# A change to a kernel

A Trainium2 kernel in raw Bass. Each change is traced through the code before it is run; then its result is given, and at the end why.

## The inputs

The reference program's inputs, by name, type and shape:

~~~text
x: float32 [4, 512, 512]
ctx_2048: float32 [4, 512, 512]
mask_BxS2_bk0: bool [4, 512]
L0_attn_in_proj_w: float32 [2320, 512]
L0_attn_out_proj_w: float32 [512, 1024]
L0_attn_D: float32 [16]
L0_attn_dt_bias: float32 [16]
L0_attn_A_log: float32 [16]
L0_attn_bnorm_w: float32 [128]
L0_attn_cnorm_w: float32 [128]
L0_attn_ln_w: float32 [512]
L0_attn_ln_b: float32 [512]
L0_ffn_W_r: float32 [512, 1]
L0_ffn_b_r: float32 [1]
L0_ffn_W1: float32 [512, 2048]
L0_ffn_b1: float32 [2048]
L0_ffn_W2: float32 [2048, 512]
L0_ffn_b2: float32 [512]
L0_ffn_position_ids: int32 [4, 1024]
L0_ffn_cache_position: int32 [1024]
L1_attn_weight_qkv: float32 [768, 512]
L1_attn_weight_proj: float32 [512, 512]
L1_ffn_w1: float32 [1408, 512]
L1_ffn_w2: float32 [512, 1408]
L1_ffn_w3: float32 [1408, 512]
~~~

## The kernel

This version passes the check below. Parts that the changes do not touch are left out, as marked.

~~~python
from contextlib import ExitStack
import numpy as np
import concourse.bass as bass
from concourse import mybir
F32 = mybir.dt.float32
F32R = mybir.dt.float32r
BF16 = mybir.dt.bfloat16
F8 = mybir.dt.float8e4
U32 = mybir.dt.uint32
U8 = mybir.dt.uint8
ALU = mybir.AluOpType
ACT = mybir.ActivationFunctionType
AX = mybir.AxisListType
SIZE = {F32: 4, F32R: 4, BF16: 2, U8: 1, F8: 1}
P = 128
BATCH, SEQ, D = 4, 512, 512
NT = BATCH * SEQ // P
TPB = SEQ // P
KD = D // P
EPS = 1e-5
DI, DS, NH, HD = 1024, 128, 16, 64
# ... lines 22 to 31 left out
QKV = AKV * AGS
SCALE = float(D) ** -0.5
ASCALE = float(AHD) ** -0.5
HID = 1408
KH = HID // P
ABS, QUARTERS = 8, 4
MAGIC = 1.5 * 2.0 ** 23
FP8_MAX = 448.0
HANDED_ON = {"squared": ("bc_squared", NT), "d_mean": ("bc_turned", NT), "e_mean": ("bcT_ready", NT),
             "f_mean": ("pair_done", NT), "e_centred": ("cb_ready", NT), "e_back": ("xs_ready", 2 * NT), "f_centred": ("sums_done", NT),
# ... lines 42 to 48 stand in the diff
    def __init__(self, engine, sig):
        self.engine, self.sig, self.seen = engine, sig, {}
    def wait_ge(self, name, count):
        if self.seen.get(name, 0) < count:
            self.engine.wait_ge(self.sig(name), count + HANDED_ON.get(name, (name, 0))[1])
            self.seen[name] = count
# ... lines 55 to 60 left out
class Banks:
    def __init__(self, banks, held):
        self.banks, self.held, self.now = banks, held, 0.0
        self.free = dict.fromkeys(range(len(banks)), 0.0)
        self.of, self.let_go = {}, {}
    def claim(self, w, key, name, count):
        at = min(self.free, key=self.free.get)
        if at in self.let_go:
            w.wait_ge(*self.let_go[at])
        self.let_go[at] = (name, count)
        self.of[key] = self.banks[at]
        long, after = self.held[key[0]]
        self.now += long
        self.free[at] = self.now + after
        return self.banks[at]
    def use(self, some):
        self.free = dict.fromkeys(some, self.now)
class Region:
    def __init__(self, nc, start, end):
        self.nc, self.at, self.end = nc, start, end
    def room(self, shape, dt):
        size = SIZE[dt]
        for extent in shape[1:]:
            size *= extent
        return -(-size // 32) * 32
    def one(self, name, shape, dt=F32):
        at, self.at = self.at, self.at + self.room(shape, dt)
        assert self.at <= self.end, (name, self.at, self.end)
        return self.nc.alloc_sbuf_tensor_at(name, list(shape), dt, offset=at)
    def ring(self, name, count, shape, dt=F32):
        return [self.one(f"{name}_{n}", shape, dt) for n in range(count)]
def decoder_kernel(nc, x_in, ctx_in, ctxT_in, mask_in, win_in, wout_in, d_in, dtb_in, alog_in, bw_in, cw_in,
                   lnw_in, lnb_in, wr_in, br_in, w1_in, b1_in, w2_in, b2_in, wqkv_in, wproj_in,
                   f1_in, f2_in, f3_in, out):
    with ExitStack() as top:
        signals = {}
        def sig(name):
            name = HANDED_ON.get(name, (name, 0))[0]
            if name not in signals:
                signals[name] = top.enter_context(nc.semaphore(name))
            return signals[name]
# ... lines 102 to 108 stand in the diff
        top_end = nc.sbuf_usable_end // 32 * 32
        fixed = Region(nc, -(-nc.sbuf_base // 32) * 32, top_end)
        x = fixed.ring("x", NT, [P, D])
# ... lines 112 to 114 left out
        ph = Region(nc, fixed.at, top_end)
# ... lines 116 to 162 left out
        def order_of(m):
            b, c = divmod(m, TPB)
# ... lines 165 to 170 stand in the diff
        place_end = rt.at
        b1, b2 = rt.one("b1", [P, KF]), rt.one("b2", [P, D])
        spare_end = rt.at
# ... lines 174 to 183 stand in the diff
        rt.at += 2 * KD * HID
        fs, abs_sum = rt.one("fs", [P, 12]), rt.one("abs_sum", [P, 8])
        chunks_start = top_end - 2 * WCHUNKS * D * SIZE[F32]
        chunk_place = Region(nc, chunks_start, top_end)
        wchunk = [chunk_place.ring(f"wchunk{m}", WCHUNKS, [P, D]) for m in range(2)]
# ... lines 189 to 195 stand in the diff
        before = ph.one("before", [P, P])
        count = ph.one("count", [P, SLOTS])
        tops = ph.one("tops", [P, BATCH])
# ... lines 199 to 214 stand in the diff
        wqkv_start = ph.at
        wqkv = ph.one("wqkv", [P, KD, QKV])
        wqkv_end = ph.at
        absd = ph.one("absd", [P, KD * HID // ABS])
        stages = [first_stage, stage, stage]
        blk_place = Region(nc, blk_start, wqkv_start)
        blk = blk_place.ring("blk", BATCH, [P, D])
        blk_end = blk_place.at
        wqkv_hi = Region(nc, fixed.at, place_start).one("wqkv_hi", [P, KD, QKV], F32R)
        wqkv_lo = Region(nc, wqkv_start, wqkv_end).one("wqkv_lo", [P, KD, QKV], F32R)
        late = [Region(nc, place_start, place_end), Region(nc, blk_start, blk_end)]
        half_start = wqkv_start - KD * HID * SIZE[F32] // 2
        after_ternary = [Region(nc, half_start, wqkv_start)]
        work = [Region(nc, fixed.at + KD * QKV * SIZE[F32R], place_start), Region(nc, place_end, spare_end),
# ... lines 229 to 248 left out
        at = spread("at", 1, [P, 3, BATCH * AH])[0]
# ... lines 250 to 291 left out
        def tensor_program(e):
            w = Waits(e, sig)
            def product(bank, pairs, start=True, stop=True):
                for n, (a, b) in enumerate(pairs):
                    made = e.matmul(bank, a, b, start=start and n == 0, stop=stop and n == len(pairs) - 1)
                return made
            def thrice(a_hi, a_lo, b_hi, b_lo):
                return [(a_hi, b_hi), (a_hi, b_lo), (a_lo, b_hi)]
# ... lines 300 to 308 left out
            def project(i, n):
# ... lines 310 to 314 left out
                w.wait_ge("uT_lo", i + 1)
# ... lines 316 to 354 left out
            def y_product(m, n):
                bank = banks.claim(w, ("y", m, n), "y_added", 2 * m + n + 1)
                w.wait_ge("xs_ready", 2 * m + 2)
                for j in range(NH // 2):
                    h = n * NH // 2 + j
                    w.wait_ge("w_ready", NG * m + h // HG + 1)
# ... lines 361 to 372 left out
            def turn_y(k, n):
                bank = banks.claim(w, ("yT", k, n), "yT_lo", 2 * k + n + 1)
                w.wait_ge("y_gated", 2 * k + n + 1)
                turn(bank, y[k % 2][:, n * 512:(n + 1) * 512], 4, ident).then_inc(sig("y_turned"), 1)
# ... lines 377 to 390 left out
            for i in range(1, NT + 2):
# ... lines 392 to 426 left out
                if old:
                    mix_out(k)
# ... lines 429 to 457 stand in the diff
                    return
                bank = banks.claim(w, ("limits", b), "scale_step", 3 * b + 1)
# ... lines 460 to 462 left out
            def spread_tops(n):
                b, c = divmod(n, TPB)
# ... lines 465 to 469 left out
            def spread_weights(n):
                b, c = divmod(n, TPB)
# ... lines 472 to 505 left out
            for n in range(NT + 7):
                t0, t1, t2, t3, t4, t5, t6, t7 = (n - lag if 0 <= n - lag < NT else None for lag in range(8))
# ... lines 508 to 529 left out
            def ffn_up(f):
# ... lines 531 to 535 left out
                for k in range(KD):
                    cols = slice(k * P, (k + 1) * P)
                    pairs += thrice(hi[:, cols], lo[:, cols], gathered_hi[:, k, :], gathered_lo[:, k, :])
                product(bank[:], pairs).then_inc(sig("up_done"), 1)
            def ffn_down(f):
                w.wait_ge("hT_lo", f + 1)
                w.wait_ge("half_lo_1", f + 1)
                for b in range(BATCH):
                    slots = slice(b * SLOTS, (b + 1) * SLOTS)
                    made = product(accs[b][:], thrice(hT_hi[f % 2][:, slots], hT_lo[f % 2][:, slots],
                                                      half_hi[1][f % 2][:], half_lo[1][f % 2][:]),
                                   start=f == 0, stop=f == KF - 1)
                made.then_inc(sig("down_done"), 1)
            def ternary_total(n):
                bank = banks.claim(w, ("total", n), "total_kept", n + 1)
                w.wait_ge("abs_summed", ABS * (n + 1))
# ... lines 552 to 562 stand in the diff
                bank = banks.claim(w, ("scatter", n), "x_routed", n + 1)
                w.wait_ge("blk_ready", b + 1)
# ... lines 565 to 575 stand in the diff
                    cols = slice(h * QKV // 2, (h + 1) * QKV // 2)
                    pairs = []
                    for k in range(KD):
                        tile = slice(k * P, (k + 1) * P)
                        pairs += thrice(d_uT_hi[:, tile], d_uT_lo[:, tile], wqkv_hi[:, k, cols], wqkv_lo[:, k, cols])
                    product(bank[:, 0:QKV // 2], pairs).then_inc(sig("qkv_done"), 1)
            def turn_o(n):
                bank = banks.claim(w, ("o", n), "oT_lo", n + 1)
                w.wait_ge(*o_whole[n])
                turn(bank, o[n % 2], KD, ident).then_inc(sig("o_turned"), 1)
            def attend_out(n):
                bank = banks.claim(w, ("attended", n), "x_attended", n + 1)
# ... lines 588 to 593 left out
                product(bank[:], pairs).then_inc(sig("attended"), 1)
# ... lines 595 to 598 left out
            def e_product(n):
# ... lines 600 to 602 left out
                w.wait_ge("q_step", 8 * BATCH)
                product(bank[:], [(eT[:, k * P:(k + 1) * P], wq[:, i // TPB, k, :]) for k in range(KD)]).then_inc(
# ... lines 605 to 615 left out
            def f_down(n):
                bank = banks.claim(w, ("down", n), "x_done", n + 1)
                w.wait_ge("hq_turned", 16 * n + 16)
                product(bank[:], [(hqT[n % 2][:, k * P:(k + 1) * P], f2[:, k, :]) for k in range(KH)]).then_inc(
                    sig("f_done"), 1)
            banks.use(range(8))
            for n in range(NT + 15):
                t0, t1, t2, t3, t4, t5, t6, t7, t8, t9, t10, t11, t12, t13, t14, t15 = behind(n, 16)
# ... lines 624 to 642 left out
        def vector_program(e):
            w, own = Waits(e, sig), Steps()
            def a_stats(g):
                b, first, end = groups[g]
                if g:
                    w.wait_ge(f"x_loaded_{b}", 64 - 16 * first)
# ... lines 649 to 657 left out
            def normal(i):
                b, c = divmod(i, TPB)
                w.wait_ge("stat_step", 10 * group_of(i) + 10)
                if i:
                    w.wait_ge("uT_lo", i)
                e.tensor_scalar(un[:], x[i][:], a_mv[b % 2][:, c, 0:1], a_rs[b % 2][:, 2, c:c + 1],
                                ALU.subtract, ALU.mult).then_inc(sig("u_ready"), 1)
# ... lines 665 to 672 left out
            def low_uT(i):
                w.wait_ge("uT_hi", i + 1)
                e.tensor_tensor(a_uT_lo[i % 2][:].rearrange("p k n -> p (k n)"), un[:],
                                a_uT_hi[i % 2][:].bitcast(F32).rearrange("p k n -> p (k n)"),
                                ALU.subtract).then_inc(sig("uT_lo"), 1)
            def low_piece(n):
                w.wait_ge("win_hi", n + 1)
                hi, lo, _, _ = todo[n]
                e.tensor_tensor(lo, piece_view(n), hi.bitcast(F32), ALU.subtract).then_inc(sig("win_lo"), 1)
# ... lines 682 to 693 left out
            def scale_bc(i):
                bank = banks.of["proj0", i, 0]
                w.wait_ge("bc_rms", 2 * i + 2)
# ... lines 697 to 726 left out
            def weigh_pair(m, q):
                G = NG * m + q
                w.wait_ge("decay_exp", G + 1)
                w.wait_ge("cb_ready", m + 1)
                e.tensor_tensor(wgt[q][:], wgt[q][:], cb[:].unsqueeze(1).broadcast_to([P, HG, P]),
                                ALU.mult).then_inc(sig("w_ready"), 1)
            def scale_off(m, n):
# ... lines 734 to 736 left out
                half = NH // 2
# ... lines 738 to 741 left out
                e.tensor_tensor(by_head(off[:]), by_head(banks.of["off", m, n][:]),
                                heads(ex[m % 2][:, 0, :], n * half, (n + 1) * half), ALU.mult).then_inc(
                    sig("off_scaled"), 1)
            def gate_y(m, n):
                cols = slice(n * 512, (n + 1) * 512)
# ... lines 747 to 752 left out
                e.tensor_tensor(part, part, banks.of["y", m, n][:], ALU.add).then_inc(sig("y_added"), 1)
                w.wait_ge("z_ready", 2 * m + 2)
                w.wait_ge("y_added", 2 * m + n + 1)
                e.tensor_tensor(part, part, zs[m % 2][:, cols], ALU.mult).then_inc(sig("y_gated"), 1)
            def gate_z(i, n):
                part = zs[i % 2][:, n * 512:(n + 1) * 512]
                w.wait_ge("z_tanh", 2 * i + n + 1)
# ... lines 760 to 785 left out
            def low_yT(k, n):
                cols = slice(n * 512, (n + 1) * 512)
                w.wait_ge("yT_hi", 2 * k + n + 1)
                e.tensor_tensor(yT_lo[:, cols], banks.of["yT", k, n][:], yT_hi[:, cols].bitcast(F32),
                                ALU.subtract).then_inc(sig("yT_lo"), 1)
            def add_mixed(k):
                w.wait_ge("x_scaled", k + 1)
# ... lines 793 to 798 stand in the diff
            scale_un(0)
            low_uT(0)
# ... lines 801 to 818 left out
            for i in range(1, NT + 2):
# ... lines 820 to 862 left out
                if new:
                    spread_hi(i, 0)
# ... lines 865 to 870 stand in the diff
                    add_state(m)
            dotted = []
            def to_fp8(val, tmp, done, n):
# ... lines 874 to 883 left out
                e.tensor_tensor(val, val, tmp, ALU.subtract).then_inc(sig(done), 1)
            def mask_scores(i):
# ... lines 886 to 889 left out
                w.wait_ge("scored", i + 1)
                e.tensor_tensor_reduce(sc[i % 3][:], banks.of["scores", i][:], hide[b % 2][:], 1.0, -3e38, ALU.add,
                                       ALU.max, s[:, 0:1]).then_inc(sig("masked"), 1)
# ... lines 893 to 902 left out
            def add_recalled(i):
                w.wait_ge("sm_step", 2 * i + 2)
                w.wait_ge("recalled", i + 1)
                if i >= 2:
                    w.wait_ge("v_mean", i - 1)
                e.scalar_tensor_tensor(out=x[i][:], in0=banks.of["read", i][:], scalar=sm[i % 3][:, 5:6], in1=x[i][:],
                                       op0=ALU.mult, op1=ALU.add, accum_out=c_mv[i % 2][:, 0:1]).then_inc(
                    sig("x_recalled"), 1)
# ... lines 911 to 966 left out
            def low_gathered(n):
# ... lines 968 to 972 left out
                e.tensor_tensor(gathered_lo[:, :, slots], banks.of["rows", b][:].rearrange("p (k s) -> p k s", k=KD),
                                gathered_hi[:, :, slots].bitcast(F32), ALU.subtract).then_inc(sig("gathered_lo"), 1)
            def memory_limits(n):
# ... lines 976 to 979 left out
                w.wait_ge(f"ctxT_loaded_{b}", 16)
# ... lines 981 to 1002 left out
            def memory_magic(b, n):
                part = wq[:, b].rearrange("p k n -> p (k n)")[:, n * 2 * SEQ:(n + 1) * 2 * SEQ]
                w.wait_ge("q_step", 4 * (2 * b + n) + 1)
# ... lines 1006 to 1009 left out
                    sig("fp8_magic"), 1)
            def quantise(n, half):
# ... lines 1012 to 1017 stand in the diff
                e.tensor_tensor(half_lo[m][f % 2][:], wchunk[m][f % WCHUNKS][:], half_hi[m][f % 2][:].bitcast(F32),
                                ALU.subtract).then_inc(sig(f"half_lo_{m}"), 1)
            def ternary_scale(n):
                w.wait_ge("totalled", n + 1)
                e.tensor_reduce(fs[:, 4 * n + 3:4 * n + 4], banks.of["total", n][:, 0:ABS], AX.X, ALU.add).then_inc(
                    sig("total_kept"), 1)
                w.wait_ge("total_kept", n + 1)
                e.tensor_scalar(fs[:, 4 * n + 1:4 * n + 2], fs[:, 4 * n + 3:4 * n + 4], 1.0 / (D * HID), EPS,
                                ALU.mult, ALU.max).then_inc(sig("vector_step"), 1)
                w.wait_ge("vector_step", own.next())
                e.reciprocal(fs[:, 4 * n + 2:4 * n + 3], fs[:, 4 * n + 1:4 * n + 2]).then_inc(sig("vector_step"), 1)
                w.wait_ge("vector_step", own.next())
            def ternary_part(n, q):
                cols = slice(q * KD * HID // QUARTERS, (q + 1) * KD * HID // QUARTERS)
# ... lines 1032 to 1041 left out
                e.tensor_scalar(dst, part, MAGIC, None, ALU.subtract, saturate=False).then_inc(sig("ternary"), 1)
            for n in range(NT + 7):
                t0, t1, t2, t3, t4, t5, t6, t7 = (n - lag if 0 <= n - lag < NT else None for lag in range(8))
                if t0 is not None:
                    memory_limits(t0)
# ... lines 1047 to 1053 stand in the diff
                    invert_sum(t1)
                if t4 is not None:
                    pick_slots(t4)
# ... lines 1057 to 1061 left out
                if t3 is not None:
                    select(t3)
                if n == NT + 4:
                    low_half(0, 1)
                if t1 is not None:
# ... lines 1067 to 1075 left out
            def low_h(f):
                w.wait_ge("hT_hi", f + 1)
                e.tensor_tensor(hT_lo[f % 2][:], c_h[f % 2][:], hT_hi[f % 2][:].bitcast(F32),
                                ALU.subtract).then_inc(sig("hT_lo"), 1)
            def low_qkv(n):
                cols = slice(n * KD // 2, (n + 1) * KD // 2)
                w.wait_ge("wqkv_hi", n + 1)
                e.tensor_tensor(wqkv_lo[:, cols, :], wqkv[:, cols, :], wqkv_hi[:, cols, :].bitcast(F32),
                                ALU.subtract).then_inc(sig("wqkv_lo"), 1)
            for f in range(KF):
                low_h(f)
                if f + 1 < KF:
                    low_half(1, f + 1)
                if f + 2 < KF:
# ... lines 1090 to 1098 stand in the diff
            w.wait_ge("down_done", KF)
            for b in range(BATCH):
# ... lines 1101 to 1103 left out
            def add_routed(n):
                i = order[n]
                b, c = divmod(i, TPB)
# ... lines 1107 to 1111 left out
            def low_du(n):
                w.wait_ge("uT_hi", 2 * NT + n + 1)
                e.tensor_tensor(d_uT_lo[:], banks.of["du", n][:], d_uT_hi[:].bitcast(F32), ALU.subtract).then_inc(
# ... lines 1115 to 1121 left out
            def attend_softmax(n):
# ... lines 1123 to 1136 left out
                e.tensor_tensor(by_key(low), by_key(raw), top_.unsqueeze(1).broadcast_to([P, s + 1, AH]),
                                ALU.subtract).then_inc(sig("at_step"), 1)
# ... lines 1139 to 1160 left out
            def low_oT(n):
                w.wait_ge("oT_ready", n + 1)
                e.tensor_tensor(oT_lo[:], banks.of["o", n][:], oT_hi[:].bitcast(F32), ALU.subtract).then_inc(
# ... lines 1164 to 1208 left out
            def f_quantise(n):
# ... lines 1210 to 1214 left out
                e.tensor_scalar(fq[:], fu[:], MAGIC, 127.0, ALU.subtract, ALU.min).then_inc(
# ... lines 1216 to 1230 left out
            def h_quantise(n):
# ... lines 1232 to 1234 left out
                e.tensor_scalar(hq[:], f_h[n % 2][:], MAGIC, 127.0, ALU.subtract, ALU.min).then_inc(
# ... lines 1236 to 1244 left out
            for n in range(NT + 15):
                t0, t1, t2, t3, t4, t5, t6, t7, t8, t9, t10, t11, t12, t13, t14, t15 = behind(n, 16)
# ... lines 1247 to 1288 left out
        def scalar_program(e):
# ... lines 1290 to 1299 left out
            def high_uT(i):
# ... lines 1301 to 1303 left out
                e.activation(a_uT_hi[i % 2][:].rearrange("p k n -> p (k n)"), un[:], ACT.Copy).then_inc(sig("uT_hi"), 1)
# ... lines 1305 to 1315 left out
            def log_dt(i):
                raw, lg = dt[i % 2][:, 0, :], dt[i % 2][:, 1, :]
                w.wait_ge("dt_step", 6 * i + 1)
                e.activation(lg, raw, ACT.Abs).then_inc(sig("dt_log"), 1)
                w.wait_ge("dt_log", 3 * i + 1)
                e.activation(lg, lg, ACT.Exp, scale=-1.0).then_inc(sig("dt_log"), 1)
                w.wait_ge("dt_log", 3 * i + 2)
                e.activation(lg, lg, ACT.Ln, bias=1.0).then_inc(sig("dt_log"), 1)
            def keep_xs(i, n):
# ... lines 1325 to 1329 left out
                e.activation(xs[i % 2][:, n * 512:(n + 1) * 512], banks.of["proj_x", i, 1 + n][:], ACT.Copy).then_inc(
                    sig("xs_ready"), 1)
            def tanh_z(i, n):
                w.wait_ge("projected", 5 * i + 4 + n)
                if i >= 2:
                    w.wait_ge("y_gated", 2 * (i - 2) + 2)
                e.activation(zs[i % 2][:, n * 512:(n + 1) * 512], banks.of["proj_z", i, 3 + n][:], ACT.Tanh,
                             scale=0.5).then_inc(sig("z_tanh"), 1)
# ... lines 1338 to 1354 left out
            def high_yT(k, n):
                w.wait_ge("y_turned", 2 * k + n + 1)
# ... lines 1357 to 1360 left out
                e.activation(yT_hi[:, n * 512:(n + 1) * 512], banks.of["yT", k, n][:], ACT.Copy).then_inc(
# ... lines 1362 to 1427 left out
            def normal_u(i):
# ... lines 1429 to 1432 left out
                e.activation(b_u[i % 2][:], x[i][:], ACT.Identity, bias=mv[:, 4:5], scale=mv[:, 3:4]).then_inc(
                    sig("u_ready"), 1)
            def normal_v(i):
                b, c = divmod(i, TPB)
# ... lines 1437 to 1440 left out
                             scale=route[b][:, 1, c:c + 1]).then_inc(sig("v_ready"), 1)
            def keep_uT(i):
# ... lines 1443 to 1449 stand in the diff
                e.activation(sc[i % 3][:], sc[i % 3][:], ACT.Exp, bias=s[:, 1:2], scale=SCALE,
                             accum_out=s[:, 3:4]).then_inc(sig("exped"), 1)
            def keep_pT(i):
# ... lines 1453 to 1459 stand in the diff
                    return
                w.wait_ge("route_turn", 4 * b + 1)
                if b:
                    w.wait_ge("route_step", 7 * (b - 1) + 1)
                e.activation(wrow[:], banks.of["row", b][:], ACT.Copy).then_inc(sig("route_kept"), 1)
            def high_gathered(n):
                b, c = divmod(n, TPB)
# ... lines 1467 to 1469 left out
                e.activation(gathered_hi[:, :, b * SLOTS:(b + 1) * SLOTS],
                             banks.of["rows", b][:].rearrange("p (k s) -> p k s", k=KD), ACT.Copy).then_inc(
                    sig("route_kept"), 1)
            def keep_place(n):
# ... lines 1474 to 1477 left out
                e.activation(place[b][:], banks.of["place", b][:], ACT.Copy).then_inc(sig("route_kept"), 1)
            def high_half(m, f):
# ... lines 1480 to 1482 left out
                else:
                    w.wait_ge("recalled", NT)
                e.activation(half_hi[m][f % 2][:], wchunk[m][f % WCHUNKS][:], ACT.Copy).then_inc(
                    sig(f"half_hi_{m}"), 1)
            def sum_abs(n, part):
                cols = slice(part * KD * HID // ABS, (part + 1) * KD * HID // ABS)
                w.wait_ge(f"stage_loaded_{part // (ABS // 2)}", 16 * (n + 1))
                if n:
                    w.wait_ge("totalled", n)
                    w.wait_ge("abs_summed", ABS * n + part)
                elif part:
# ... lines 1494 to 1508 stand in the diff
                    high_half(1, 0)
# ... lines 1510 to 1518 stand in the diff
                if t5 is not None:
                    keep_row(t5)
# ... lines 1521 to 1526 left out
                if t0 is not None:
                    normal_u(t0)
# ... lines 1529 to 1537 left out
            def keep_x(i):
                b, c = divmod(i, TPB)
# ... lines 1540 to 1544 left out
            for f in range(KF):
                gelu(f)
                if f + 1 < KF:
                    high_half(1, f + 1)
# ... lines 1549 to 1555 stand in the diff
            w.wait_ge("w_loaded", 16)
            w.wait_ge("up_done", KF)
            for n in range(2):
                cols = slice(n * KD // 2, (n + 1) * KD // 2)
                e.activation(wqkv_hi[:, cols, :], wqkv[:, cols, :], ACT.Copy).then_inc(sig("wqkv_hi"), 1)
            def high_du(n):
# ... lines 1562 to 1564 left out
                e.activation(d_uT_hi[:], banks.of["du", n][:], ACT.Copy).then_inc(sig("uT_hi"), 1)
            def keep_qkv(n, h):
# ... lines 1567 to 1570 left out
                e.activation(qkv[n % 6][:, h * QKV // 2:(h + 1) * QKV // 2],
                             banks.of["qkv", n, h][:, 0:QKV // 2], ACT.Copy).then_inc(sig("qkv_ready"), 1)
# ... lines 1573 to 1576 left out
            def high_oT(n):
                w.wait_ge("o_turned", n + 1)
                w.wait_ge("attended", n)
                e.activation(oT_hi[:], banks.of["o", n][:], ACT.Copy).then_inc(sig("oT_ready"), 1)
            def keep_eT(n):
                w.wait_ge("eu_turned", n + 1)
                w.wait_ge("crossed", n)
                e.activation(eT[:], banks.of["eu", n][:], ACT.Copy).then_inc(sig("eT_ready"), 1)
# ... lines 1585 to 1632 left out
            def f_round(n):
                w.wait_ge("f_scale", n + 1)
                e.activation(fu[:], fu[:], ACT.Copy, bias=MAGIC, scale=fm[n % 12][:, 3:4]).then_inc(
                    sig("f_rounded"), 1)
            def h_round(n):
                w.wait_ge("h_scale", n + 1)
                e.activation(f_h[n % 2][:], f_h[n % 2][:], ACT.Copy, bias=MAGIC, scale=fm[n % 12][:, 9:10]).then_inc(
# ... lines 1640 to 1642 left out
            w.wait_ge("q_step", 8 * BATCH)
            w.wait_ge("w_loaded", 32)
            e.activation(wproj_hi[:], wproj[:], ACT.Copy).then_inc(sig("wproj_hi"), 1)
            for n in range(NT + 15):
                t0, t1, t2, t3, t4, t5, t6, t7, t8, t9, t10, t11, t12, t13, t14, t15 = behind(n, 16)
# ... lines 1648 to 1683 left out
        def gpsimd_program(e):
# ... lines 1685 to 1690 left out
            def stats(g):
                b, first, end = groups[g]
                r1, r2, rr, gain, shift, tmp = (a_rs[b % 2][:, n, first:end] for n in range(6))
                mean, var = a_mv[b % 2][:, first:end, 0], a_mv[b % 2][:, first:end, 1]
                half, n = mhalf[:, 0:end - first], 10 * g
# ... lines 1696 to 1719 left out
                e.tensor_scalar(s[:, 0:2], s[:, 0:2], 1.0 / DS, EPS, ALU.mult, ALU.add).then_inc(sig("bc_rms"), 1)
                w.wait_ge("bc_rms", 2 * i + 1)
                e.tensor_tensor(s[:, 2:4], s[:, 0:2], mhalf[:, 0:2], ALU.pow).then_inc(sig("bc_rms"), 1)
# ... lines 1723 to 1758 left out
            def add_off(m, n):
# ... lines 1760 to 1762 left out
                cols = slice(n * 512, (n + 1) * 512)
# ... lines 1764 to 1862 left out
                e.tensor_tensor(view, view, scale, ALU.mult).then_inc(sig("q_step"), 1)
# ... lines 1864 to 1867 left out
                e.tensor_tensor(half_memory(b, n), half_memory(b, n), qtmp[:], ALU.add).then_inc(sig("q_step"), 1)
# ... lines 1869 to 1875 left out
                e.tensor_tensor(view, view, scale, ALU.mult).then_inc(sig("q_step"), 1)
# ... lines 1877 to 1884 left out
            for n in range(NT + 7):
                t0, t1, t2, t3, t4, t5, t6, t7 = (n - lag if 0 <= n - lag < NT else None for lag in range(8))
# ... lines 1887 to 1990 left out
            e.tensor_tensor(wproj_lo[:], wproj[:], wproj_hi[:].bitcast(F32), ALU.subtract).then_inc(sig("wproj_lo"), 1)
            for n in range(NT + 15):
                t0, t1, t2, t3, t4, t5, t6, t7, t8, t9, t10, t11, t12, t13, t14, t15 = behind(n, 16)
# ... lines 1994 to 2020 left out
        def sync_program(e):
# ... lines 2022 to 2025 left out
            def load_piece(n):
                if rounds[n]:
                    w.wait_ge("win_lo", lands[:n].index(lands[n]) + 1)
                e.dma_start(piece_view(n), todo[n][2]).then_inc(sig(f"land_{lands[n]}"), 16)
            def load_memory(b):
                if b < in_win:
                    w.wait_ge("projected", len(cuts) * NT)
                else:
                    w.wait_ge("x_mixed", NT)
                e.dma_start(wq[:, b], ctxT_in[b]).then_inc(sig(f"ctxT_loaded_{b}"), 16)
                w.wait_ge("x_mixed", NT)
                if b >= 2:
                    w.wait_ge("hidden", b - 1)
                e.dma_start(mk[b % 2][:], mask_in[b:b + 1, :].broadcast_to([P, SEQ])).then_inc(
                    sig(f"mask_loaded_{b % 2}"), 16)
                if b >= 2:
                    w.wait_ge("recalled", TPB * (b - 1))
                e.dma_start(ctx[b % 2][:], ctx_in[b]).then_inc(sig(f"ctx_loaded_{b % 2}"), 16)
            def load_chunk(f):
                for m, src in enumerate((w1_in, w2_in)):
                    if f >= WCHUNKS:
                        w.wait_ge(f"half_lo_{m}", f - WCHUNKS + 1)
                    e.dma_start(wchunk[m][f % WCHUNKS][:], src[:, f, :]).then_inc(
# ... lines 2049 to 2054 stand in the diff
                    w.wait_ge("ternary", QUARTERS + (half + 1) * QUARTERS // 2)
                e.dma_start(stages[n][:, cols], (f1_in, f3_in, f2_in)[n][:, cols]).then_inc(
                    sig(f"stage_loaded_{half}"), 16)
            e.dma_start(x[0][:], x_in[0]).then_inc(sig("x_first"), 16)
            load_piece(0)
# ... lines 2060 to 2075 left out
            load_memory(0)
            e.dma_start(wr[:], wr_in.broadcast_to([P, D])).then_inc(sig("small_loaded"), 16)
            e.dma_start(br[:], br_in.broadcast_to([P, 1])).then_inc(sig("small_loaded"), 16)
            load_memory(1)
            e.dma_start(b1[:], b1_in).then_inc(sig("small_loaded"), 16)
# ... lines 2081 to 2090 stand in the diff
                    load_stage(1, 0)
                    load_stage(1, 1)
# ... lines 2093 to 2112 left out
            for n in range(NT + 15):
                t0, t1, t2, t3, t4, t5, t6, t7, t8, t9, t10, t11, t12, t13, t14, t15 = behind(n, 16)
# ... lines 2115 to 2127 left out
def kernel(**inputs):
    import concourse.bacc as bacc
    from concourse.bass_utils import run_bass_kernel_spmd as run
    def turned(a, tiles):
# ... lines 2132 to 2135 left out
    ctx = g["ctx_2048"]
# ... lines 2137 to 2173 left out
~~~

## The check

Each version is built for the chip and then run in the instruction-level simulator with its race detector on. The run must end, and the outputs must be finite and agree with the reference within bounds. A version can fail by a data race, a semaphore race, a deadlock, NaN or inf, wrong values, a read of memory that it has not written, or a refusal by the build. The simulator fills memory that was never written with NaN and refuses most reads of bytes that still belong to an earlier tile.

## Change 1, to the kernel above

~~~diff
--- before.py
+++ after.py
@@ -42,7 +42,9 @@
              "f_scale": ("ex_ready", NT), "f_rounded": ("y_skip", NT), "h_scale": ("x_scaled", NT),
              "oT_lo": ("z_ready", 2 * NT), "wproj_hi": ("yT_hi", 2 * NT), "wproj_lo": ("yT_lo", 2 * NT),
              "h_rounded": ("out_done", NT), "h_gain": ("bc_scaled", NT), "v_ready": ("y_done", 2 * NT),
-             "q_step": ("y_gated", 2 * NT), "u_mean": ("y_turned", 2 * NT), "v_mean": ("y_added", 2 * NT)}
+             "q_step": ("y_gated", 2 * NT), "u_mean": ("y_turned", 2 * NT), "v_mean": ("y_added", 2 * NT),
+             "pT_lo": ("z_tanh", 2 * NT), "ctxT_hi": ("dt_log", 3 * NT), "ctxT_lo": ("bc_rms", 2 * NT),
+             "ctx_hi": ("decay_exp", 4 * NT), "ctx_lo": ("w_ready", 4 * NT)}
 def behind(n, lags):
     return [n - lag if 0 <= n - lag < NT else None for lag in range(lags)]
 class Waits:
@@ -102,7 +104,7 @@
         banks = Banks([top.enter_context(nc.psum_tensor(f"bank{i}", [P, 512], F32)) for i in range(8)], {
             "un": (0.5, 4.5), "proj0": (1.5, 7), "proj_x": (2.8, 2), "proj_z": (2.8, 3), "bcT": (0.3, 2.5),
             "sums": (0.6, 2), "pair": (0.3, 2), "decay": (0.6, 2.5), "off": (0.9, 3), "y": (1.8, 3), "state": (0.9, 3),
-            "yT": (0.5, 7.5), "out": (5.5, 2), "u": (0.5, 2.5), "scores": (3.5, 3), "p": (0.5, 2), "read": (3.5, 3),
+            "yT": (0.5, 7.5), "out": (5.5, 2), "u": (0.5, 3), "scores": (2.6, 3), "p": (0.5, 3), "read": (2.6, 3),
             "row": (0.6, 2), "pos": (0.5, 2), "rows": (5, 3), "place": (0.5, 2), "acc": (0, 0), "up": (2.8, 2),
             "scatter": (0.9, 2), "du": (0.5, 3), "qkv": (2.1, 2), "o": (0.5, 2), "attended": (3.5, 2), "eu": (0.5, 2), "limits": (0.3, 12), "total": (0.3, 5),
             "e": (3.5, 2), "g": (0.8, 2), "h": (0.8, 3), "down": (2.4, 2)})
@@ -165,6 +167,8 @@
             return 3 * b + c - 1, 3 * b + c
         rt = Region(nc, fixed.at, top_end)
         gathered_hi, gathered_lo = (rt.one(n, [P, KD, BATCH * SLOTS], F32R) for n in ("gathered_hi", "gathered_lo"))
+        halves = Region(nc, rt.at, top_end)
+        ctxT_hi, ctxT_lo = (rt.one(n, [P, KD, SEQ], F32R) for n in ("ctxT_hi", "ctxT_lo"))
         place_start = rt.at
         place = rt.ring("place", BATCH, [P, SEQ])
         route = rt.ring("route", BATCH, [P, 8, TPB])
@@ -174,10 +178,16 @@
         in_win = (win_end - rt.at) // (KD * SEQ * SIZE[F32])
         wq = rt.one("wq", [P, BATCH, KD, SEQ])
         bscale = rt.one("bscale", [P, BATCH, 4, KD * KD])
+        read_place = Region(nc, rt.at, rt.at + 2 * KD * HID)
+        ctx_hi, spare = read_place.one("ctx_hi", [P, TPB, D], F32R), read_place.one("spare", [P, SEQ])
         first_absd = Region(nc, rt.at, top_end).one("first_absd", [P, KD * HID // ABS])
         f1 = rt.one("f1", [P, KD, HID], F8)
         f1_end = rt.at
         rt.at += KD * HID
+        turned = Region(nc, rt.at, rt.at + KD * HID * SIZE[F32])
+        b_uT_hi, b_uT_lo = (turned.ring(n, 2, [P, D], F32R) for n in ("b_uT_hi", "b_uT_lo"))
+        pT_hi, pT_lo = (turned.ring(n, 2, [P, SEQ], F32R) for n in ("pT_hi", "pT_lo"))
+        sc = turned.ring("sc", 3, [P, SEQ])
         first_stage = Region(nc, rt.at, top_end).one("first_stage", [P, KD * HID])
         f3, f2 = rt.one("f3", [P, KD, HID], F8), rt.one("f2", [P, KH, D], F8)
         f2_end = rt.at
@@ -189,7 +199,9 @@
         qtmp_start = chunks_start - 2 * SEQ * SIZE[F32]
         qtmp = Region(nc, qtmp_start, chunks_start).one("qtmp", [P, 2 * SEQ])
         ph = Region(nc, rt.at, qtmp_start)
+        ctx_start = ph.at
         ctx = ph.ring("ctx", 2, [P, TPB, D])
+        ctx_lo = Region(nc, ctx_start, ph.at).ring("ctx_lo", 2, [P, TPB, D], F32R)
         mk = ph.ring("mk", 2, [P, SEQ], U8)
         hide = ph.ring("hide", 2, [P, SEQ])
         wr, br = ph.one("wr", [P, D]), ph.one("br", [P, 1])
@@ -199,16 +211,14 @@
         b_mv = ph.ring("b_mv", 2, [P, 8])
         c_mv = ph.ring("c_mv", 2, [P, 8])
         b_squares = ph.one("b_squares", [P, D], BF16)
-        b_u, b_uT = ph.ring("b_u", 2, [P, D]), ph.ring("b_uT", 2, [P, D])
-        sc = ph.ring("sc", 3, [P, SEQ])
-        pT = ph.ring("pT", 2, [P, SEQ])
+        b_u = ph.ring("b_u", 2, [P, D])
         sm = ph.ring("sm", 3, [P, 6])
         u3 = ph.ring("u3", 2, [P, TPB, D])
-        wrow, spare = ph.one("wrow", [P, SEQ]), ph.one("spare", [P, SEQ])
+        wrow = ph.one("wrow", [P, SEQ])
         pick = ph.one("pick", [P, TPB, SLOTS])
+        half_hi, half_lo = ([halves.ring(f"{n}{m}", 2, [P, D], F32R) for m in range(2)] for n in ("half_hi", "half_lo"))
         ph = Region(nc, rt.at, qtmp_start)
         blk_start = ph.at
-        half_hi, half_lo = ([ph.ring(f"{n}{m}", 2, [P, D], F32R) for m in range(2)] for n in ("half_hi", "half_lo"))
         c_h = ph.ring("c_h", 2, [P, BATCH * SLOTS])
         hT_hi, hT_lo = (ph.ring(n, 2, [P, BATCH * SLOTS], F32R) for n in ("hT_hi", "hT_lo"))
         stage = ph.one("stage", [P, KD * HID])
@@ -429,29 +439,33 @@
                 if mix:
                     state_product(m)
             def turn_u(i):
-                bank = banks.claim(w, ("u", i), "uT_hi", NT + i + 1)
+                bank = banks.claim(w, ("u", i), "uT_lo", NT + i + 1)
                 w.wait_ge("u_ready", NT + i + 1)
                 turn(bank, b_u[i % 2], KD, ident).then_inc(sig("u_turned"), 1)
             def scores(i):
                 b = i // TPB
                 bank = banks.claim(w, ("scores", i), "masked", i + 1)
-                w.wait_ge("uT_hi", NT + i + 1)
-                w.wait_ge(f"ctxT_loaded_{b}", 16)
-                uT = b_uT[i % 2]
-                product(bank[:], [(uT[:, k * P:(k + 1) * P], wq[:, b, k, :]) for k in range(KD)]).then_inc(
-                    sig("scored"), 1)
+                w.wait_ge("uT_lo", NT + i + 1)
+                for k in range(KD):
+                    w.wait_ge("ctxT_lo", 2 * b + k // 2 + 1)
+                    cols = slice(k * P, (k + 1) * P)
+                    made = product(bank[:], thrice(b_uT_hi[i % 2][:, cols], b_uT_lo[i % 2][:, cols], ctxT_hi[:, k, :],
+                                                   ctxT_lo[:, k, :]), start=k == 0, stop=k == KD - 1)
+                made.then_inc(sig("scored"), 1)
             def turn_p(i):
-                bank = banks.claim(w, ("p", i), "pT_ready", i + 1)
+                bank = banks.claim(w, ("p", i), "pT_lo", i + 1)
                 w.wait_ge("exped", i + 1)
                 turn(bank, sc[i % 3], TPB, ident).then_inc(sig("p_turned"), 1)
             def recall(i):
                 b = i // TPB
                 bank = banks.claim(w, ("read", i), "x_recalled", i + 1)
-                w.wait_ge("pT_ready", i + 1)
-                w.wait_ge(f"ctx_loaded_{b % 2}", 16 * (b // 2 + 1))
-                t = pT[i % 2]
-                product(bank[:], [(t[:, k * P:(k + 1) * P], ctx[b % 2][:, k, :]) for k in range(TPB)]).then_inc(
-                    sig("recalled"), 1)
+                w.wait_ge("pT_lo", i + 1)
+                for k in range(TPB):
+                    w.wait_ge("ctx_lo", 2 * b + k // 2 + 1)
+                    cols = slice(k * P, (k + 1) * P)
+                    made = product(bank[:], thrice(pT_hi[i % 2][:, cols], pT_lo[i % 2][:, cols], ctx_hi[:, k, :],
+                                                   ctx_lo[b % 2][:, k, :]), start=k == 0, stop=k == TPB - 1)
+                made.then_inc(sig("recalled"), 1)
             def turn_limits(n):
                 b, c = divmod(n, TPB)
                 if c:
@@ -552,11 +566,11 @@
                 e.matmul(bank[:, 0:ABS], ones[:], abs_sum[:], start=True, stop=True).then_inc(sig("totalled"), 1)
             ffn_up(0)
             for f in range(KF):
-                if f in (0, 6, 13):
-                    ternary_total((0, 6, 13).index(f))
                 if f + 1 < KF:
                     ffn_up(f + 1)
                 ffn_down(f)
+                if f in (2, 6, 12):
+                    ternary_total((2, 6, 12).index(f))
             def scatter(n):
                 i = order[n]
                 b, c = divmod(i, TPB)
@@ -565,11 +579,11 @@
                 e.matmul(bank[:], place[b][:, c * P:(c + 1) * P], blk[b][:], start=True, stop=True).then_inc(
                     sig("scattered"), 1)
             def turn_du(n):
-                bank = banks.claim(w, ("du", n), "uT_lo", NT + n + 1)
+                bank = banks.claim(w, ("du", n), "uT_lo", 2 * NT + n + 1)
                 w.wait_ge("u_ready", 2 * NT + n + 1)
                 turn(bank, d_u, KD, ident).then_inc(sig("u_turned"), 1)
             def qkv_product(n):
-                w.wait_ge("uT_lo", NT + n + 1)
+                w.wait_ge("uT_lo", 2 * NT + n + 1)
                 w.wait_ge("wqkv_lo", 2)
                 for h in range(2):
                     bank = banks.claim(w, ("qkv", n, h), "qkv_ready", 2 * n + h + 1)
@@ -793,6 +807,11 @@
                 w.wait_ge("out_done", k + 1)
                 e.scalar_tensor_tensor(out=x[k][:], in0=banks.of["out", k][:], scalar=0.5, in1=x[k][:],
                                        op0=ALU.mult, op1=ALU.add, accum_out=b_sum[:, k:k + 1]).then_inc(sig("x_mixed"), 1)
+            def low_keys(b, half):
+                rows = slice(half * KD // 2, (half + 1) * KD // 2)
+                w.wait_ge("ctxT_hi", 2 * b + half + 1)
+                e.tensor_tensor(ctxT_lo[:, rows, :], wq[:, b, rows, :], ctxT_hi[:, rows, :].bitcast(F32),
+                                ALU.subtract).then_inc(sig("ctxT_lo"), 1)
             a_stats(0)
             normal(0)
             low_piece(0)
@@ -865,6 +884,9 @@
                     spread_hi(i, 1)
                 if i + 3 < NT and (i + 3) % TPB == 0:
                     a_stats((i + 3) // TPB + 1)
+                if i == NT + 1:
+                    low_keys(0, 0)
+                    low_keys(0, 1)
                 if old:
                     add_mixed(k)
                 if mix:
@@ -1012,6 +1034,27 @@
                 b, c = divmod(n, TPB)
                 if c == TPB - 1 and b < BATCH - 1:
                     memory_magic(b, half)
+            def low_u(i):
+                w.wait_ge("uT_hi", NT + i + 1)
+                e.tensor_tensor(b_uT_lo[i % 2][:], banks.of["u", i][:], b_uT_hi[i % 2][:].bitcast(F32),
+                                ALU.subtract).then_inc(sig("uT_lo"), 1)
+            def low_p(i):
+                w.wait_ge("pT_ready", i + 1)
+                e.tensor_tensor(pT_lo[i % 2][:], banks.of["p", i][:], pT_hi[i % 2][:].bitcast(F32),
+                                ALU.subtract).then_inc(sig("pT_lo"), 1)
+            def low_ctxT(n, half):
+                b, c = divmod(n, TPB)
+                if c or b == 0:
+                    return
+                low_keys(b, half)
+            def low_ctx(n, half):
+                b, c = divmod(n, TPB)
+                if c:
+                    return
+                rows = slice(half * TPB // 2, (half + 1) * TPB // 2)
+                w.wait_ge("ctx_hi", 2 * b + half + 1)
+                e.tensor_tensor(ctx_lo[b % 2][:, rows, :], ctx[b % 2][:, rows, :], ctx_hi[:, rows, :].bitcast(F32),
+                                ALU.subtract).then_inc(sig("ctx_lo"), 1)
             w.wait_ge("x_mixed", NT)
             def low_half(m, f):
                 w.wait_ge(f"half_hi_{m}", f + 1)
@@ -1047,7 +1090,14 @@
                 if t3 is not None:
                     quantise(t3, 1)
                 if t0 is not None:
+                    low_ctxT(t0, 0)
+                    low_ctxT(t0, 1)
+                    low_u(t0)
                     mask_scores(t0)
+                if t1 is not None:
+                    low_ctx(t1, 0)
+                    low_ctx(t1, 1)
+                    low_p(t1)
                 if t2 is not None:
                     memory_scales(t2)
                 if t1 is not None:
@@ -1090,9 +1140,9 @@
                     low_half(0, f + 2)
                 if f in (4, 6):
                     memory_magic(BATCH - 1, f // 2 - 2)
-                if f in (0, 7, 14):
-                    ternary_scale((0, 7, 14).index(f))
-                for n, first in enumerate((0, 7, 14)):
+                if f in (3, 7, 13):
+                    ternary_scale((3, 7, 13).index(f))
+                for n, first in enumerate((3, 7, 14)):
                     if first <= f < first + QUARTERS:
                         ternary_part(n, f - first)
             w.wait_ge("small_loaded", 144)
@@ -1443,7 +1493,7 @@
                 w.wait_ge("u_turned", NT + i + 1)
                 if i >= 2:
                     w.wait_ge("scored", i - 1)
-                e.activation(b_uT[i % 2][:], banks.of["u", i][:], ACT.Copy).then_inc(sig("uT_hi"), 1)
+                e.activation(b_uT_hi[i % 2][:], banks.of["u", i][:], ACT.Copy).then_inc(sig("uT_hi"), 1)
             def exp_scores(i):
                 s = sm[i % 3]
                 w.wait_ge("bias_ready", i + 1)
@@ -1453,7 +1503,7 @@
                 w.wait_ge("p_turned", i + 1)
                 if i >= 2:
                     w.wait_ge("recalled", i - 1)
-                e.activation(pT[i % 2][:], banks.of["p", i][:], ACT.Copy).then_inc(sig("pT_ready"), 1)
+                e.activation(pT_hi[i % 2][:], banks.of["p", i][:], ACT.Copy).then_inc(sig("pT_ready"), 1)
             def keep_row(n):
                 b, c = divmod(n, TPB)
                 if c < TPB - 1:
@@ -1494,15 +1544,36 @@
                     w.wait_ge("abs_summed", part)
                 e.activation((absd if n else first_absd)[:], stages[n][:, cols], ACT.Abs,
                              accum_out=abs_sum[:, part:part + 1]).then_inc(sig("abs_summed"), 1)
-            def sum_first(n):
-                if n >= NT - ABS:
-                    sum_abs(0, n + ABS - NT)
+            def high_keys(b, half):
+                rows = slice(half * KD // 2, (half + 1) * KD // 2)
+                w.wait_ge(f"ctxT_loaded_{b}", 16)
+                if b:
+                    w.wait_ge("scored", TPB * b)
+                e.activation(ctxT_hi[:, rows, :], wq[:, b, rows, :], ACT.Copy).then_inc(sig("ctxT_hi"), 1)
+            def high_ctxT(n, half):
+                b, c = divmod(n, TPB)
+                if c or b == 0:
+                    return
+                high_keys(b, half)
+            def high_ctx(n, half):
+                b, c = divmod(n, TPB)
+                if c:
+                    return
+                rows = slice(half * TPB // 2, (half + 1) * TPB // 2)
+                w.wait_ge(f"ctx_loaded_{b % 2}", 16 * (b // 2 + 1))
+                if b:
+                    w.wait_ge("recalled", TPB * b)
+                e.activation(ctx_hi[:, rows, :], ctx[b % 2][:, rows, :], ACT.Copy).then_inc(sig("ctx_hi"), 1)
+            high_keys(0, 0)
+            high_keys(0, 1)
             w.wait_ge("x_mixed", NT)
             for n in range(NT + 7):
                 t0, t1, t2, t3, t4, t5, t6, t7 = (n - lag if 0 <= n - lag < NT else None for lag in range(8))
                 if t0 is not None:
                     square_u(t0)
                 if t3 is not None:
+                    high_ctx(t3, 0)
+                    high_ctx(t3, 1)
                     keep_pT(t3)
                 if n == NT + 4:
                     high_half(0, 0)
@@ -1510,9 +1581,9 @@
                     high_half(0, 1)
                 if t4 is not None:
                     square_v(t4)
-                if t7 is not None:
-                    sum_first(t7)
                 if t1 is not None:
+                    high_ctxT(t1, 0)
+                    high_ctxT(t1, 1)
                     keep_uT(t1)
                 if t7 is not None:
                     high_gathered(t7)
@@ -1549,7 +1620,7 @@
                 if f + 2 < KF:
                     high_half(0, f + 2)
                 keep_x(f)
-                for n, first in ((1, 2), (2, 10)):
+                for n, first in ((0, 0), (1, 3), (2, 10)):
                     for part in range(3 * (f - first), min(3 * (f - first) + 3, ABS)):
                         if part >= 0:
                             sum_abs(n, part)
@@ -2049,6 +2120,8 @@
                         sig(f"wchunk_loaded_{f % WCHUNKS}"), 16)
             def load_stage(n, half):
                 cols = slice(half * KD * HID // 2, (half + 1) * KD * HID // 2)
+                if n == 0:
+                    w.wait_ge("recalled", NT)
                 if n == 1:
                     w.wait_ge("route_kept", 3 * BATCH)
                 if n == 2:
@@ -2081,10 +2154,10 @@
             e.dma_start(b2[:], b2_in.broadcast_to([P, D])).then_inc(sig("small_loaded"), 16)
             for f in range(WCHUNKS):
                 load_chunk(f)
+            load_memory(2)
+            load_memory(3)
             load_stage(0, 0)
             load_stage(0, 1)
-            load_memory(2)
-            load_memory(3)
             for f in range(WCHUNKS, KF):
                 load_chunk(f)
                 if f == 4:
~~~

### Trace

1. The diff, in order.
- HANDED_ON: `pT_lo`, `ctxT_hi`, `ctxT_lo`, `ctx_hi`, `ctx_lo` ride on `z_tanh`, `dt_log`, `bc_rms`, `decay_exp`, `w_ready`.
- Banks: weights for "u", "scores", "p", "read".
- SBUF: `ctxT_hi/lo` after `gathered`, `halves` over them; `ctx_hi` and `spare` in `read_place`, over `f1` and the bytes after it; `b_uT`, `pT`, `sc` in `turned` over `first_stage`; `ctx_lo` over `ctx`; `half_hi/lo` leave the FFN region.
- Tensor: `scores` and `recall` become three products; `ternary_total` at the end of f = 2, 6, 12; `uT_lo` base moves to 2*NT.
- Vector: `low_keys`, `low_u`, `low_p`, `low_ctxT`, `low_ctx`; `ternary_scale` at 3, 7, 13.
- Scalar: `high_keys`, `high_ctxT`, `high_ctx`; `sum_first` removed, `sum_abs(0, ...)` moves to the FFN loop.
- Sync: `load_stage(0, ...)` waits `recalled` NT and moves behind `load_memory(2)` and `(3)`.

2. Do the handed-on bases match? NT = 16. `tanh_z` gives 2 per i, so 32; `log_dt` 3, so 48; `bc_rms` 2, so 32. `decay_exp` and `w_ready` count `NG * m + q`; with four heads to a 512-wide bank NG is 4, so 64. `ctxT_lo` is the only one whose new incrementer (Vector) differs from a phase-A one (GpSimd) while phase A still runs. Vector waited `bc_rms` 32 in `scale_bc(15)` before `low_keys(0, 0)`, so no earlier wait can be met by the new increments.

3. Space sums. `turned` holds 22528 bytes (4*1408*4): 8192 for `b_uT`, 8192 for `pT`, 6144 for `sc`, total 22528, an exact fit. `read_place` holds 11264: 8192 + 2048 = 10240. `half_hi/lo` take 16384, the size of `ctxT_hi` plus `ctxT_lo`. Phase-B buffers lose 4096 + 6144 + 4096 + 2048 = 16384, the same 16384 that `rt` gains. No overflow.

4. Are operands legal? `ctxT_hi`, `ctx_hi`, `b_uT_hi`, `pT_hi` are F32R SBUF outputs of Copy; the lows are Vector subtracts with at most one PSUM input (`banks.of["u", i]` or `["p", i]`). That meets the Trainium skill's PSUM page, which allows a VectorE instruction one PSUM tensor input. Scalar and Vector read the "u" bank in turn: `low_u` waits `uT_hi`, and the claim now releases on `uT_lo`. No bank conflict there.

5. Reuse of the highs and lows. `keep_uT(i)` waits `scored` i-1, and `low_u(i)` waits `uT_hi`, so both rings of two are free; `pT` does the same through `recalled` i-1. `high_keys(b)` waits `scored` 4b, and `low_keys` waits on it. `ctx_lo[b % 2]` replaces `ctx[b % 2]` in place, element on element, after `ctx_hi` of that half; the next load into that slot waits `recalled` 4*(b-1). At b = 2 that is 4, the whole of batch 0. Clean.

6. `high_keys(0, 0)` runs before Scalar's `x_mixed` wait. Could it hang? Vector's `low_keys(0, 0)` at i = 17 precedes `add_mixed(15)`, so `ctxT_loaded_0` must not need `x_mixed`. `load_memory(0)` waits only `projected` when `0 < in_win`; `in_win` rests on `win_end`, which is left out. The bytes under `ctxT_hi` in phase A are left out as well. Nothing printed makes either wrong.

7. Phase-B order. Vector trip n: `low_u(n)`, `mask_scores(n)`, `low_p(n-1)`. `low_p(n-1)` needs `keep_pT(n-1)` on Scalar trip n+2, after `keep_uT(n)` on trip n+1. The Tensor loop's lags are left out; `recall(n-1)` in front of `scores(n)` would close a cycle, but no printed line shows that order.

8. Overlays at the FFN. `high_half` waits `recalled` NT for its first uses, and `recall(15)` follows the last reads of `ctxT`. `c_h` and `hT` now cover 0 to 12288 of the old `ctx`; `stage` covers 12288 to 34816, and `load_stage(1)` waits `route_kept` 12, the end of routing. `tops` at 24608 lay under `hT_lo` before, so it was dead by then already. `blk` now covers `c_h` and `hT_hi`; it is written after `down_done` KF. These close.

9. `first_stage` now covers `sc`, `pT` and `b_uT`. `load_stage(0, ...)` waits `recalled` 16, after `turn_p(15)` and `recall(15)`. `load_memory(2)` and `(3)` are issued first, so that wait can be met. Data order holds.

10. The removed `sum_first` carried waits with it. Before, Scalar took all eight parts at t7 for n = 8..15, each behind `stage_loaded_0` or `_1` at 16; the last part stood before `high_gathered(15)`, whose `route_kept` is part of the 12 that `load_stage(1)` waits for. So both stage-0 waits were over before a second DMA on either semaphore was issued. What orders them now?

11. Scalar's new waits: f = 0 takes parts 0-2, f = 1 takes 3-5, f = 2 takes 6-7. Parts 4 to 7 have `part // (ABS // 2)` = 1, so the first wait for `stage_loaded_1` at 16 stands at f = 1, after `high_half(1, 2)`, `high_half(0, 3)` and `keep_x(1)`.

12. Sync's side: `load_chunk(4)`, then under `if f == 4:` `load_stage(1, 0)` and `load_stage(1, 1)`, both with only `route_kept` 12. `load_chunk(4)` waits `half_lo_m` at 5 - WCHUNKS. WCHUNKS is left out, but 4 must lie in `range(WCHUNKS, KF)`, so it is at most 4.
- At 4 the need is `half_lo_1` = 1, made from `high_half(1, 0)`, ahead of the FFN loop; neither half is ordered.
- At 3 the need is 2, from `high_half(1, 1)` at f = 0, ahead of that trip's `sum_abs`; neither is ordered.
- At 2 the need is 3, from `high_half(1, 2)` at f = 1. Half 0's wait at f = 0 is then behind, but half 1's wait at f = 1 is not.
- Only at 1 would the need (4, from f = 2) order both.

13. Is a shared semaphore safe here because sync issues the DMAs in order? The Trainium skill's DMA page says completion is not FIFO per issuing engine, and that with two DMAs in flight on one semaphore a wait can pass before the first has landed. `stage_loaded_1` takes 16 from `load_stage(0, 1)` and 16 from `load_stage(1, 1)`; a wait for 16 with both in flight can be filled by either. In time stage 0 is issued much earlier, but no wait guarantees it.

14. The rest of the FFN. `ternary_total(0)` after `ffn_down(2)` needs `abs_summed` 8, done by Scalar at f = 2; Scalar's f = 3 waits `totalled` 1, whose inputs come from f <= 2. Vector's `ternary_scale(0)` at f = 3 follows. `load_stage(2)` still waits on `ternary`. No cycle.

15. Weighing: the new overlays and counts close. What stays open is `stage_loaded_1` (and `_0` for three or four chunk slots): the move of `sum_abs(0, ...)` past `route_kept` took away the order between the 16-wait and stage 1's increments. It is open for every possible WCHUNKS but 1. The forecast is a semaphore race at Scalar's stage-0 wait. What remains uncertain is the unseen WCHUNKS, and whether the detector reports an order that timing alone keeps.

Verdict before the run: it fails with a semaphore race (chance of passing: 35 in 100).

### Result

The version failed with a semaphore race.

~~~text
SemaphoreRace: SP (I-13323) increments semaphore 247:stage_loaded_0 from 16 to 32 and is not ordered after Activation (I-10524)'s wait for it >= 16, which can be met by SP (I-13312) (incremented it to 16) and also by this update: on hardware the wait may pass after either.
~~~

## Trying a fix

Steps 10 to 13 found it. The message names half 0: SP's 16 to 32 is `load_stage(1, 0)`, and Activation's wait for 16 is in `sum_abs(0, ...)`. A repair must order each stage-1 half after its stage-0 wait; `abs_summed` supplies this for both, keeping the move.

~~~diff
--- before.py
+++ after.py
@@ -2125,4 +2125,5 @@
                 if n == 1:
                     w.wait_ge("route_kept", 3 * BATCH)
+                    w.wait_ge("abs_summed", (half + 1) * ABS // 2)
                 if n == 2:
                     w.wait_ge("ternary", QUARTERS + (half + 1) * QUARTERS // 2)
~~~

Parts 0 to 3 give `abs_summed` 4 and parts 4 to 7 give 8, so each stage-1 increment follows the matching wait for 16. The new risk is a deadlock: sync stops until Scalar finishes f = 2, which needs chunks up to 4, and `load_chunk(4)` is issued first. `totalled` gates only later parts. The counts close; left-out lines, or a fault hidden by this one, could still fail. Chance of passing: 82 in 100.

The patched version passed the check.

The run confirms that waits for 4 and 8 on `abs_summed` end this race without a deadlock; the patched version was not run on a chip. They cure the fault in both halves but add more order than needed: parts 0 and 4 alone already stand behind the 16-waits. Given up is the overlap of each stage-1 load with Scalar's remaining parts of that half. The printed code shows no other place to mend: `load_stage(2, ...)` is held by `ternary`. The "must" of the try was too strict: a stage-1 load that sync issues only after its own wait for 16 on that half's `stage_loaded` semaphore would be ordered after the increments that Scalar's wait counts, and that is safe too.

## Why change 1 failed

An increment that a wait did not count but that could also meet it is safe only when it is ordered after that wait, or after the increments that the wait counted. Before the change, the stage-0 parts ran in the routing loop, likely ahead of the last `route_kept`, which gave the first order. The Trainium skill's DMA page gives the chip side: two DMAs in flight on one semaphore can fill a count early, so Scalar could read stale `first_stage` bytes.

The trace in hindsight. Steps 10 to 13 decided it, and they hold. Step 12 rested on the unseen WCHUNKS. The message names `stage_loaded_0`, which by that step's table rules out 1 and 2 and leaves 3 or 4. Step 15 led with `stage_loaded_1`, the half that stays open in more cases; the same gap holds there, and the patched version closes it with count 8. Step 10 leaned on the left-out guard of `high_gathered`. The passing run settles, for the simulator, the doubts of steps 6 and 7 about phase-A bytes and Tensor lags.

To carry over. When a consumer of a DMA semaphore moves later, check that the next DMA on that same semaphore is still issued only after the consumer's earlier wait has passed, or after the increments that this wait counts; a gate that used to imply this may no longer do so.
